# A change to a kernel

A Trainium2 kernel in raw Bass. Each change is traced through the code before it is run; then its result is given, and at the end why.

## The inputs

From the reference program:

~~~python
kernel_name = 'mk_conv_seq_d2_conv_nchw384_r4_236d52'
~~~

The reference program's inputs, by name, type and shape:

~~~text
x: float32 [32, 96, 16, 16]
L0_conv_qkv_w: float32 [96, 288]
L0_conv_qkv_b: float32 [288]
L0_conv_proj_w: float32 [96, 96]
L0_conv_proj_b: float32 [96]
L0_conv_rel_bias: float32 [225, 12]
L0_conv_norm1_g: float32 [96]
L0_conv_norm1_b: float32 [96]
L0_conv_norm2_g: float32 [96]
L0_conv_norm2_b: float32 [96]
L0_conv_fc1_w: float32 [96, 384]
L0_conv_fc1_b: float32 [384]
L0_conv_fc2_w: float32 [384, 96]
L0_conv_fc2_b: float32 [96]
L1_conv_ln_g: float32 [96, 16, 16]
L1_conv_ln_b: float32 [96, 16, 16]
L1_conv_wq_p: float32 [8, 12, 12]
L1_conv_bq_p: float32 [8, 12]
L1_conv_wq_d: float32 [96, 1, 3, 3]
L1_conv_bq_d: float32 [96]
L1_conv_wk_p: float32 [8, 12, 12]
L1_conv_bk_p: float32 [8, 12]
L1_conv_wk_d: float32 [96, 1, 3, 3]
L1_conv_bk_d: float32 [96]
L1_conv_wv_p: float32 [8, 12, 12]
L1_conv_bv_p: float32 [8, 12]
L1_conv_wv_d: float32 [96, 1, 3, 3]
L1_conv_bv_d: float32 [96]
L1_conv_alpha: float32 [8]
L1_conv_w_f: float32 [96, 96]
L1_conv_b_f: float32 [96]
~~~

## The kernel

This version passes the check below. Parts that the changes do not touch are left out, as marked.

~~~python
from contextlib import ExitStack
import numpy as np
import concourse.bass as bass
from concourse import mybir
ALU = mybir.AluOpType
ACT = mybir.ActivationFunctionType
AX_X = mybir.AxisListType.X
F32 = mybir.dt.float32
B, C, H, W = 32, 96, 16, 16
N = H * W
HEADS, HD = 12, 8
WS, SS = 8, 4
WN = WS * WS
GROUP = 4
NG = HEADS // GROUP
PAIRS = 2
HP = HEADS // 2
SC = HEADS * WN
VC = HD + 1
HID = 4 * C
HT = HID // 128
REL = 2 * WS - 1
# ... lines 23 to 28 stand in the diff
PADW = W + 2
SIDE = 3
TAPS = SIDE * SIDE
STACK = SIDE * HC + SIDE + 1
PATCH = (H - 1) * PADW + W
CHUNK = 2 * N
# ... lines 35 to 38 left out
def need(engine, semaphore, count):
    if isinstance(count, int) and count <= 0:
        return
    engine.wait_ge(semaphore, count)
# ... lines 43 to 47 left out
    image_loop(engine, step, tail=2)
    step(B, B // 2, 0)
def image_loop(engine, step, tail=1, lead=1, between=None, start=0):
# ... lines 51 to 68 left out
def fill(nc, free, square, count):
    for _ in range(count):
        nc.tensor.matmul(free, square, square, start=True, stop=True, skip_group_check=True)
def is_image(t, other):
    return isinstance(t, int) and t == other
def build(nc, a):
    ctx = ExitStack()
    with ctx:
        def sb(name, shape, dt=F32):
            return ctx.enter_context(nc.sbuf_tensor(name, shape, dt))
        def sem(name):
            return ctx.enter_context(nc.semaphore(name))
        stream = sb("stream", [C, B * N])
        ident = sb("ident", [128, 128])
        center = sb("center", [C, C])
        average = sb("average", [C, C])
        w = {name: sb(name, shape) for name, shape in (
            ("fc1", [C, HID]), ("fc2", [128, HT, C]), ("fc1_b", [128, HT]), ("fc2_b", [128, C // 32]),
            ("norm2_g", [C, 1]), ("norm2_b", [C, 1]),
# ... lines 88 to 101 stand in the diff
    return ap.rearrange("p (r c) -> p r c", c=width)
def shifted(ap, p):
    rows = grid(ap)
    if p == 0:
        return rows[:, :, SS:SS + WS]
    wrapped = rows[:, :, WS + SS:W]
# ... lines 108 to 110 left out
def weight_loads(a, w):
# ... lines 112 to 128 left out
            (w["point_b"][:, k:k + 1], a[f"L1_conv_b{n}_p"].rearrange("h (c a) -> (h c) a", a=1)),
            (w["taps"][:, k, :], a[f"L1_conv_w{n}_d"].rearrange("c a i j -> c (a i j)")),
            (w["taps_b"][:, k:k + 1], a[f"L1_conv_b{n}_d"].rearrange("(c a) -> c a", a=1)),
        ]
# ... lines 133 to 139 stand in the diff
        return ctx.enter_context(nc.psum_tensor(name, [128, count, 512], F32))
    head_mask = sb("head_mask", [C, GROUP])
    shift_mask = sb("shift_mask", [128, PAIRS, WN])
    rel_rows = sb("rel_rows", [128, WN, HEADS])
    bias = sb("bias", [128, PAIRS, SC])
# ... lines 145 to 148 left out
    b_q = sb("b_q", [C, 1])
    b_k = sb("b_k", [C, 1])
    b_v = sb("b_v", [C, 1])
# ... lines 152 to 157 stand in the diff
    eps = sb("eps", [128, 1])
    rstd = sb("rstd", [128, 2])
    scaled = sb("scaled", [128, 2, C])
    x_now = sb("x_now", [C, 2, N])
    normed = sb("normed", [C, N])
    q_sb = sb("q_sb", [C, N])
    k_blocks = sb("k_blocks", [C, GROUP, N])
# ... lines 165 to 171 left out
    ps_scores = bank("ps_scores", NG)
    ps_probs = bank("ps_probs", 2)
    ps_out = bank("ps_out")
    ps_a = bank("ps_a")
    ps_b = bank("ps_b")
    ps_tokens = ps_a[:, 0, 0:2 * C].rearrange("p (h c) -> p h c", c=C)
    ps_scaled = ps_a[0:C, 0, N:2 * N]
    ps_folded = ps_scores[0:C, 2, 0:3 * C]
    ps_q, ps_k = (ps_scores[0:C, g, GROUP * WN:GROUP * WN + N] for g in range(2))
    ps_v = ps_b[:, 0, 0:2 * C].rearrange("p (w q d) -> p w q d", w=2 * PAIRS, d=HD)
    ps_proj = ps_b[0:C, 0, 0:N]
# ... lines 183 to 188 stand in the diff
    rel_in = sem("rel_in")
    set_up = sem("set_up")
    bias_set = sem("bias_set")
# ... lines 192 to 197 stand in the diff
    stream_in = [sem("stream_in0"), sem("stream_in1")]
    s = {n: sem(n) for n in (
        "tokens_ready", "stats_ready", "spread_ready", "log_ready", "rstd_ready", "scaled_ready", "turned_back", "normed_ready",
        "q_ready", "k_ready", "q_copied", "k_copied", "v_ready", "v_copied",
# ... lines 202 to 207 stand in the diff
    def _(sp):
        def column(name):
            return a[name].rearrange("(c a) -> c a", a=1)
        first = ((center[:, :], a["c_center"]), (w_in[:, :], a["L0_conv_qkv_w"]),
# ... lines 212 to 214 left out
                 (head_mask[:, :], a["c_head_mask"]))
        second = (*((shift_mask[WN * top:WN * (top + 1), left, :], a["c_shift_mask"][WN * left:WN * (left + 1), top])
                    for top in range(2) for left in range(2)), (average[:, :], a["c_average"]),
# ... lines 218 to 223 stand in the diff
            sp.dma_start(x_now[:, par, 0:N - SS * W], image[:, SS * W:N]).then_inc(x_now_in[par], 16)
            sp.dma_start(x_now[:, par, N - SS * W:N], image[:, 0:SS * W]).then_inc(x_now_in[par], 16)
        def load_stream(t):
# ... lines 227 to 229 left out
            at = t * N
            sp.dma_start(stream[:, at:at + N - SS * W], image[:, SS * W:N]).then_inc(stream_in[par], 16)
            sp.dma_start(stream[:, at + N - SS * W:at + N], image[:, 0:SS * W]).then_inc(stream_in[par], 16)
        load(0, 0)
        sp.dma_start(ident[:, :], a["c_ident"]).then_inc(turning_in, 16)
# ... lines 235 to 243 left out
        sp.wait_ge(zeroed_final, 1)
# ... lines 245 to 253 left out
    def _(pool):
        nc.gpsimd.memset(eps[:, :], EPS).then_inc(zeroed, 1)
        table = a["L0_conv_rel_bias"]
        for upper in range(2):
            for y in range(WS):
                runs = bass.AP(table.tensor, y * REL * HEADS, [[HEADS, WS], [REL * HEADS, WS], [1, WS * HEADS]])
                at = upper * WN + y * WS
# ... lines 261 to 268 left out
        nc.gpsimd.memset(w_late["final"][:, :], 0.0).then_inc(zeroed_final, 1)
        pool.wait_ge(rel_in, 16 * 2 * WS)
        pool.wait_ge(second_in, 16 * SECOND)
        for p in range(PAIRS):
            nc.gpsimd.tensor_tensor(bias[:, p, :].rearrange("p (h m) -> p h m", m=WN),
                                    rel_rows[:, ::-1, :].rearrange("p m h -> p h m"),
                                    shift_mask[:, p, :].unsqueeze(1).to_broadcast((128, HEADS, WN)),
                                    ALU.add).then_inc(bias_set, 1)
        def subtract_peak(t, p, par):
            u = t * 2 + p
            pool.wait_ge(s["peak_ready"], u + 1)
            sc = scores[:, par, p, :].rearrange("p (h m) -> p h m", m=WN)
            nc.gpsimd.tensor_tensor(sc, sc, peak[:, par, p, :].unsqueeze(2).to_broadcast((128, HEADS, WN)),
                                    ALU.subtract).then_inc(s["shifted"], 1)
# ... lines 283 to 289 stand in the diff
            act.wait_ge(s["spread_ready"], (t + 1) * 2)
            need(act, s["rstd_ready"], t)
            nc.scalar.activation(log_var[:, :], spread[:, :, 1], ACT.Ln, bias=eps[:, 0:1]).then_inc(s["log_ready"], 1)
            act.wait_ge(s["log_ready"], t + 1)
            need(act, s["scaled_ready"], t * 2)
            nc.scalar.activation(rstd[:, :], log_var[:, :], ACT.Exp, scale=-0.5).then_inc(s["rstd_ready"], 1)
        def scale(t):
            act.wait_ge(s["rstd_ready"], t + 1)
            need(act, s["turned_back"], t)
            for h in range(2):
                nc.scalar.activation(scaled[:, h, :], ps_tokens[:, h, :], ACT.Copy,
                                     scale=rstd[:, h:h + 1]).then_inc(s["scaled_ready"], 1)
        def copy_normed(t):
            act.wait_ge(s["turned_back"], t + 1)
            need(act, s["v_ready"], t)
            for p in range(PAIRS):
                nc.scalar.copy(window_rows(normed[:, p * 2 * WN:(p + 1) * 2 * WN], p),
                               shifted(ps_scaled, p)).then_inc(s["normed_ready"], 1)
# ... lines 308 to 322 left out
        def exponent(t, p, par):
            act.wait_ge(s["shifted"], t * 2 + p + 1)
            nc.scalar.activation(scores[:, par, p, :], scores[:, par, p, :], ACT.Exp).then_inc(s["probs_ready"], 1)
        def copy_turned(t, p):
# ... lines 327 to 329 left out
            nc.scalar.copy(probs_t[:, :], ps_turned).then_inc(s["turned_copied"], 1)
        def copy_ot(t, p, par):
            act.wait_ge(s["ot_ready"], t * 2 + p + 1)
            need(act, s["proj_ready"], t - 1)
            nc.scalar.copy(shifted(out_t[:, par, :], p), window_rows(ps_ot, p)).then_inc(s["ot_copied"], 1)
        nc.scalar.preload_act_table_set("natural_log_exp_and_others")
        act.wait_ge(zeroed, 1)
        def step(t, half, par):
# ... lines 338 to 342 left out
                copy_q(t + 2)
            if real(t + 3):
                inverse_deviation(t + 3)
# ... lines 346 to 351 stand in the diff
                exponent(t + 1, 1, 1 - par)
            if real(t + 3):
# ... lines 354 to 361 stand in the diff
        def set_up_projection():
            dve.wait_ge(second_in, 16 * SECOND)
            dve.wait_ge(pe_set, 4)
            nc.vector.tensor_tensor(b_proj[:, :], ps_out[0:C, 0, 0:1], cols[:, 5:6], ALU.add).then_inc(set_up, 1)
        def measure(t):
            dve.wait_ge(s["tokens_ready"], t + 1)
            need(dve, s["spread_ready"], t * 2)
            for h in range(2):
                nc.vector.bn_stats(token_stats[:, h, :], ps_tokens[:, h, :]).then_inc(s["stats_ready"], 1)
        def await_stats(t):
            need(dve, s["log_ready"], t)
            dve.wait_ge(s["stats_ready"], (t + 1) * 2)
        def gather_spread():
            for h in range(2):
                nc.vector.bn_aggr(spread[:, h, :], token_stats[:, h, :]).then_inc(s["spread_ready"], 1)
# ... lines 377 to 409 left out
        def add_residual(t, half, par):
# ... lines 411 to 413 left out
            nc.vector.scalar_tensor_tensor(out=dst, in0=ps_proj, scalar=b_proj[:, 0:1], in1=dst,
                                           op0=ALU.add, op1=ALU.add).then_inc(s["residual_done"], 1)
        def prepare():
            dve.wait_ge(consts_in, 16 * FIRST)
            nc.vector.tensor_scalar(w_gained[:, :], w_in[:, :], cols[:, 0:1], None, ALU.mult).then_inc(set_up, 1)
            dve.wait_ge(pe_set, 3)
            nc.vector.tensor_tensor(b_q[:, :], ps_out[0:C, 0, 0:1], cols[:, 2:3], ALU.add).then_inc(set_up, 1)
            nc.vector.tensor_tensor(b_k[:, :], ps_out[0:C, 0, 1:2], cols[:, 3:4], ALU.add).then_inc(set_up, 1)
            nc.vector.tensor_tensor(b_v[:, :], ps_out[0:C, 0, 2:3], cols[:, 4:5], ALU.add).then_inc(set_up, 1)
            dve.wait_ge(set_up, 3)
            nc.vector.tensor_scalar(b_q[:, :], b_q[:, :], SCALE, None, ALU.mult).then_inc(set_up, 1)
            dve.wait_ge(folded, 1)
            nc.vector.tensor_copy(w_qkv[:, :], ps_folded).then_inc(centred, 1)
        def step(t, half, par):
            if real(t + 3):
                gather_spread()
            if is_image(t, -3):
                prepare()
            if real(t + 2):
# ... lines 433 to 445 stand in the diff
                measure(t + 4)
# ... lines 447 to 454 stand in the diff
            pe.wait_ge(consts_in, 16 * FIRST)
            for k in range(3):
                nc.tensor.matmul(ps_out[0:C, 0, k:k + 1], w_in[:, k * C:(k + 1) * C], cols[:, 1:2],
                                 start=True, stop=True, skip_group_check=True).then_inc(pe_set, 1)
# ... lines 459 to 462 left out
        def fold_mean():
            pe.wait_ge(set_up, 1)
            nc.tensor.matmul(ps_folded, center[:, :], w_gained[:, :], start=True, stop=True).then_inc(folded, 1)
        def turn_tokens(t, half, par):
            pe.wait_ge(x_now_in[par], (half + 1) * 32)
            need(pe, s["scaled_ready"], t * 2)
            need(pe, s["normed_ready"], t * PAIRS)
            for h in range(2):
                mm = nc.tensor.transpose(ps_tokens[:, h, :], x_now[:, par, h * 128:(h + 1) * 128], ident[0:C, 0:C])
            mm.then_inc(s["tokens_ready"], 1)
        def turn_back(t):
            pe.wait_ge(s["scaled_ready"], (t + 1) * 2)
            for h in range(2):
                mm = nc.tensor.transpose(ps_scaled[:, h * 128:(h + 1) * 128], scaled[:, h, :], ident[:, :])
            mm.then_inc(s["turned_back"], 1)
        def make_q_and_k(t):
# ... lines 479 to 482 left out
            nc.tensor.matmul(ps_q, w_qkv[:, 0:C], normed[:, :], start=True, stop=True,
                             skip_group_check=True).then_inc(s["q_ready"], 1)
            nc.tensor.matmul(ps_k, w_qkv[:, C:2 * C], normed[:, :], start=True, stop=True,
                             skip_group_check=True).then_inc(s["k_ready"], 1)
        def make_v(t):
            need(pe, s["residual_done"], t - 2)
            heads = w_qkv[:, 2 * C:3 * C].rearrange("c (q e d) -> c q e d", e=2, d=HD)
            for window in range(2 * PAIRS):
                for e in range(2):
                    mm = nc.tensor.matmul(ps_v[64 * e:64 * e + 64, window, :, :], normed[:, window * WN:(window + 1) * WN],
                                          heads[:, :, e, :], start=True, stop=True, skip_group_check=True)
            mm.then_inc(s["v_ready"], 1)
        def score(t, p):
# ... lines 496 to 499 left out
            for g in range(NG):
                ch = slice(32 * g, 32 * g + 32)
                for w in range(2):
                    tokens = slice((2 * p + w) * WN, (2 * p + w + 1) * WN)
                    q, k = q_sb[ch, tokens], k_blocks[ch, :, tokens]
                    mm = nc.tensor.matmul(ps_scores[64 * w:64 * w + 64, g, 0:GROUP * WN], q, k, start=True, stop=True,
                                          skip_group_check=True)
            mm.then_inc(s["scores_ready"], 1)
        def turn(t, p, par):
# ... lines 509 to 511 left out
            for q in range(HP):
                mm = nc.tensor.transpose(ps_turned[:, q * 128:(q + 1) * 128],
                                         scores[:, par, p, q * 128:(q + 1) * 128], ident[:, :])
            mm.then_inc(s["turned"], 1)
        def weigh(t, p, par):
# ... lines 517 to 521 left out
            pe.wait_ge(s["turned_copied"], u + 1)
            for q in range(HP):
                for top in range(2):
                    mm = nc.tensor.matmul(ps_out[64 * top:64 * top + 64, 0, q * 2 * VC:(q + 3) * 2 * VC],
# ... lines 526 to 528 left out
            mm.then_inc(s["pv_ready"], 1)
        def turn_heads(t, p):
            u = t * 2 + p
            pe.wait_ge(s["heads_ready"], u + 1)
            nc.tensor.transpose(ps_ot, heads_out[:, :], ident[:, :]).then_inc(s["ot_ready"], 1)
        def project(t, par):
            pe.wait_ge(s["ot_copied"], (t + 1) * 2)
            pe.wait_ge(s["v_copied"], up_to(t + 2) * 2)
# ... lines 537 to 557 stand in the diff
                fill(nc, free, blank[:, :], 10)
            if real(t + 2):
                score(t + 2, 0)
            if is_image(t, -2):
# ... lines 562 to 569 stand in the diff
                turn_back(t + 3)
            if real(t + 2):
                make_v(t + 2)
            if real(t + 1):
                weigh(t + 1, 0, 1 - par)
            if is_image(t, -2):
                fill(nc, free, blank[:, :], 4)
            if real(t + 2):
                score(t + 2, 1)
            if real(t + 4):
                turn_tokens(t + 4, half + 2, par)
            if is_image(t, -3):
                fold_q_k_v()
                fold_mean()
                fill(nc, free, blank[:, :], 6)
            if is_image(t, -2):
# ... lines 586 to 649 stand in the diff
        slice_x(1)
        for g in range(GROUPS):
            for c in range(SLICES):
                join_y(g, c)
            if g + 2 < GROUPS:
                sp.wait_ge(x_in[g % 2], (g // 2 + 1) * PARTS)
                slice_x(g + 2)
# ... lines 657 to 731 stand in the diff
            if g > 0:
                down(g - 1, 2)
            if more:
                for c in range(SLICES):
                    turn_back(g + 1, c)
        for c in range(SLICES):
            down(GROUPS - 1, c)
# ... lines 739 to 823 stand in the diff
            nc.vector.tensor_copy(normed[:, c, :], ps_turn[:, c % 2, :]).then_inc(s["normed_ready"], 1)
        def images(ap):
            return ap.rearrange("p (j n) -> p j n", n=N)
        def add_residual(g, c):
            n, par = g * SLICES + c, g % 2
            dve.wait_ge(s["y_ready"], n + 1)
            dve.wait_ge(x_in[par], (g // 2 + 1) * PARTS)
            need(dve, y_out[par], g // 2 * PARTS)
            y, x, to = images(ps_y[:, n % 2, :]), images(x_sliced[:, par, c, :]), images(y_sliced[:, par, c, :])
            for here, there in ((slice(0, N - SS * W), slice(SS * W, N)), (slice(N - SS * W, N), slice(0, SS * W))):
                nc.vector.scalar_tensor_tensor(out=to[:, :, there], in0=y[:, :, here], scalar=w["fc2_b"][:, c:c + 1],
                                               in1=x[:, :, here], op0=ALU.add, op1=ALU.add).then_inc(s["mixed_ready"], 1)
        def take_moments(g, first, last):
# ... lines 837 to 868 stand in the diff
                take_moments(g - 2, 7, 8)
            if more:
                for c in range(SLICES):
                    copy_normed(g + 1, c)
            if g > 0:
                add_residual(g - 1, 2)
        add_residual(GROUPS - 1, 0)
# ... lines 876 to 889 left out
def channel_attention(nc, ctx, sem, stream, mixed, stats, ident, average, w, stack_ones, out):
    def sb(name, shape, dt=F32):
        return ctx.enter_context(nc.sbuf_tensor(name, shape, dt))
    def bank(name, count=1):
        return ctx.enter_context(nc.psum_tensor(name, [128, count, 512], F32))
# ... lines 895 to 898 left out
    log_var = sb("log_var3", [C, B])
    eps = sb("eps3", [C, 1])
# ... lines 901 to 911 left out
    tokens = sb("tokens", [128, 2, ROUNDS, 128])
# ... lines 913 to 928 left out
    ps_y = ps_y_bank[0:C, 0, 0:N]
# ... lines 930 to 957 left out
    def gather(engine, t, lap, slot, half, landed):
# ... lines 959 to 961 left out
        for i in range(SIDE):
            rows = bass.AP(image.tensor, image.offset + half * TILE_HEADS * HC * PADW * PADW + i * PADW,
# ... lines 964 to 1011 left out
    def _(act):
# ... lines 1013 to 1046 left out
        for place, kind in enumerate((1, 0, 2)):
            act.wait_ge(weights_turned, SIDE * (kind + 1))
            for half in range(ROUNDS):
                rows, heads = slice(64 * half, 64 * half + STACK), slice(half * HALF_C, (half + 1) * HALF_C)
# ... lines 1051 to 1076 left out
    def _(dve):
# ... lines 1078 to 1105 left out
        def copy_tokens(t):
            dve.wait_ge(s["tok_ready"], t + 1)
            need(dve, s["gram_ready"], t)
            nc.vector.tensor_copy(tokens[:, :, :, :], ps_tok).then_inc(s["tok_copied"], 1)
# ... lines 1110 to 1142 left out
        for k in range(3):
            taps = w["taps"][:, k, :].rearrange("p (i j) -> p j i", i=SIDE)
            for half in range(ROUNDS):
                at = 64 * half
# ... lines 1147 to 1172 left out
    def _(pe):
        free = ps_av[0:C, 0:C]
# ... lines 1175 to 1190 left out
        def convolve(t, slot, kind, ps, ready):
            for j in range(SIDE):
                for r in range(ROUNDS):
                    rows = slice(64 * r, 64 * r + STACK)
# ... lines 1195 to 1203 left out
        def turn_tokens(t):
            pe.wait_ge(s["qk_copied"], t + 1)
            need(pe, s["tok_copied"], t)
            for n in range(2):
                for r in range(ROUNDS):
                    mm = nc.tensor.transpose(ps_tok[:, n, r, :], qk_sb[:, r, n * 128:(n + 1) * 128], ident[:, :])
            mm.then_inc(s["tok_ready"], 1)
# ... lines 1211 to 1293 left out
~~~

## The check

Each version is built for the chip and then run in the instruction-level simulator with its race detector on. The run must end, and the outputs must be finite and agree with the reference within bounds. A version can fail by a data race, a semaphore race, a deadlock, NaN or inf, wrong values, a read of memory that it has not written, or a refusal by the build. The simulator fills memory that was never written with NaN and refuses most reads of bytes that still belong to an earlier tile.

## Change 1, to the kernel above

~~~diff
--- before.py
+++ after.py
@@ -23,6 +23,9 @@
 NH2, HC = 8, 12
 HALF_C = C // 2
 TILE_HEADS = 4
+QUARTERS = 4
+SLICES = C // 32
+BLOCKS = 4
 ROUNDS = NH2 // TILE_HEADS
 EPS = 1e-5
 SCALE = HD ** -0.5
@@ -88,14 +91,23 @@
             ("ln_g", [C, N]), ("ln_b", [C, N]),
             ("point", [C, 3, HC]), ("point_b", [C, 3]), ("taps", [C, 3, TAPS]), ("taps_b", [C, 3]),
             ("final", [C, 128]), ("final_b", [C, 1]), ("alpha", [C, 1]))}
+        m = {name: sb(name, shape) for name, shape in (
+            ("fc1_sliced", [128, SLICES, HID]), ("fc1_b_folded", [128, HT]), ("eps2", [128, 1]),
+            ("token_stats2", [128, 2, BLOCKS, 6]), ("spread_mlp", [128, QUARTERS, BLOCKS, 2]),
+            ("log_var2", [128, QUARTERS, BLOCKS]), ("rstd2", [128, QUARTERS, BLOCKS]),
+            ("tokens2", [128, QUARTERS, BLOCKS, C]), ("scaled2", [128, BLOCKS, SLICES, QUARTERS, 32]),
+            ("normed2", [128, SLICES, CHUNK]))}
+        s2 = {n: sem(n + "_2") for n in (
+            "tokens_ready", "stats_ready", "spread_ready", "tokens_copied", "log_ready", "rstd_ready", "scaled_ready",
+            "turned_ready", "normed_ready", "hidden_ready", "gelu_ready", "y_ready", "mixed_ready", "moments_ready")}
         weights_in = sem("weights_in")
         zeroed_final = sem("zeroed_final")
         with ExitStack() as p1:
-            window_attention(nc, p1, a, sem, stream, ident, center, average, w, weights_in, zeroed_final)
+            window_attention(nc, p1, a, sem, stream, ident, center, average, w, m, s2, weights_in, zeroed_final)
         mixed = sb("mixed", [C, B * N])
         stats = sb("stats", [C, B, 6])
         with ExitStack() as p2:
-            mlp(nc, p2, sem, stream, mixed, stats, ident, center, average, w)
+            mlp(nc, p2, sem, stream, mixed, stats, ident, average, w, m, s2)
         with ExitStack() as p3:
             channel_attention(nc, p3, sem, stream, mixed, stats, ident, average, w, a["c_stack_ones"], a["out"])
 def grid(ap, width=W):
@@ -133,7 +145,7 @@
     loads += [(w["alpha"][h * HC:(h + 1) * HC, :],
                a["L1_conv_alpha"][h:h + 1].rearrange("(b a) -> b a", a=1).to_broadcast((HC, 1))) for h in range(NH2)]
     return loads
-def window_attention(nc, ctx, a, sem, stream, ident, center, average, w_late, weights_in, zeroed_final):
+def window_attention(nc, ctx, a, sem, stream, ident, center, average, w_late, m, s2, weights_in, zeroed_final):
     def sb(name, shape, dt=F32):
         return ctx.enter_context(nc.sbuf_tensor(name, shape, dt))
     def bank(name, count=1):
@@ -152,6 +164,7 @@
     b_proj = sb("b_proj", [C, 1])
     blank = sb("blank", [C, C])
     w_gained = sb("w_gained", [C, 3 * C])
+    fc1_gained = sb("fc1_gained", [C, HID])
     token_stats = sb("token_stats", [128, 2, 6])
     spread = sb("spread", [128, 2, 2])
     log_var = sb("log_var", [128, 2])
@@ -183,6 +196,10 @@
     ps_turned = ps_probs.rearrange("p b c -> p (b c)")[:, 0:SC]
     ps_pv = ps_out[:, 0, 0:HEADS * VC].rearrange("p (h c) -> p h c", c=VC)
     ps_ot = ps_out[0:C, 0, 384:512]
+    first_homes = [ps_scores[:, 0, :], ps_scores[:, 1, :], ps_scores[:, 2, :], ps_a[:, 0, :]]
+    ps_fold = [ps_probs[:, c % 2, 0:HID] for c in range(SLICES)]
+    ps_fold_b = ps_a[:, 0, BLOCKS * C:BLOCKS * C + HT]
+    ps_slices = [ps_probs[:, 1 - c % 2, :] for c in range(SLICES)]
     turning_in = sem("turning_in")
     consts_in = sem("consts_in")
     second_in = sem("second_in")
@@ -192,6 +209,11 @@
     pe_set = sem("pe_set")
     folded = sem("folded")
     centred = sem("centred")
+    gained = sem("gained_mlp")
+    fold_ready = sem("fold_ready")
+    fold_copied = sem("fold_copied_mlp")
+    fc1_b_set = sem("fc1_b_set")
+    eps2_set = sem("eps2_set")
     zeroed = sem("zeroed")
     blanked = sem("blanked")
     x_now_in = [sem("x_now_in0"), sem("x_now_in1")]
@@ -202,6 +224,7 @@
         "scores_ready", "biased", "peak_ready", "shifted", "probs_ready", "turned", "turned_copied",
         "pv_ready", "recip_ready", "heads_ready", "ot_ready", "ot_copied", "proj_ready", "residual_done")}
     FIRST, SECOND = 8, 7
+    LATE = 44
     x = a["x"]
     block = ctx.enter_context(nc.Block())
     @block.sync
@@ -218,6 +241,7 @@
                   (w_proj[:, :], a["L0_conv_proj_w"]), (cols[:, 5:6], column("L0_conv_proj_b")))
         assert (len(first), len(second)) == (FIRST, SECOND)
         late = weight_loads(a, w_late)
+        assert len(late) == LATE
         def load(t, par):
             need(sp, s["tokens_ready"], t - 1)
             image = x[bass.ds(t, 1)].rearrange("a c h w -> c (a h w)")
@@ -283,7 +307,10 @@
         def step(t, half, par):
             subtract_peak(t, 0, par)
             subtract_peak(t, 1, par)
+        nc.gpsimd.memset(m["eps2"][:, :], EPS).then_inc(eps2_set, 1)
         image_loop(pool, step)
+        for r in range(QUARTERS):
+            scale_tokens(nc, pool, m, s2, 0, r)
     @block.scalar
     def _(act):
         def inverse_deviation(t):
@@ -346,6 +373,8 @@
                 scale(t + 3)
             if real(t + 1):
                 copy_turned(t + 1, 0)
+            if is_image(t, B - 2):
+                copy_tokens(nc, act, m, s2, 0, by_blocks(first_homes[0]))
             if real(t):
                 copy_ot(t, 1, par)
             if real(t + 1):
@@ -354,8 +383,23 @@
                 copy_normed(t + 3)
             if real(t + 2):
                 copy_v(t + 2, par)
+            if is_image(t, B - 2):
+                copy_tokens(nc, act, m, s2, 1, by_blocks(first_homes[1]))
             if real(t + 1):
                 copy_turned(t + 1, 1)
+            if is_image(t, B - 1):
+                copy_tokens(nc, act, m, s2, 2, by_blocks(first_homes[2]))
+                copy_fold(0)
+                copy_fold(1)
+                copy_tokens(nc, act, m, s2, 3, by_blocks(first_homes[3]))
+                act.wait_ge(eps2_set, 1)
+                token_deviation(nc, act, m, s2, 0)
+                copy_fold(2)
+                copy_tokens(nc, act, m, s2, 4, by_blocks(first_homes[0]))
+                copy_tokens(nc, act, m, s2, 5, by_blocks(first_homes[1]))
+        def copy_fold(c):
+            act.wait_ge(fold_ready, c + 1)
+            nc.scalar.copy(m["fc1_sliced"][:, c, :], ps_fold[c]).then_inc(fold_copied, 1)
         led_image_loop(act, step)
     @block.vector
     def _(dve):
@@ -433,13 +477,28 @@
                 copy_k(t + 2)
             if real(t):
                 weigh_heads(t, 1)
+            if is_image(t, B - 2):
+                measure_tokens(nc, dve, m, s2, 0, by_blocks(first_homes[0]))
             if real(t - 1):
                 add_residual(t - 1, half, par)
+            if is_image(t, B - 2):
+                measure_tokens(nc, dve, m, s2, 1, by_blocks(first_homes[1]))
+            if is_image(t, B - 1):
+                nc.vector.tensor_scalar(fc1_gained[:, :], w_late["fc1"][:, :], w_late["norm2_g"][:, 0:1], None,
+                                        ALU.mult).then_inc(gained, 1)
+                dve.wait_ge(s2["tokens_ready"], QUARTERS)
+                nc.vector.tensor_tensor(m["fc1_b_folded"][:, :], ps_fold_b, w_late["fc1_b"][:, :], ALU.add).then_inc(fc1_b_set, 1)
+                measure_tokens(nc, dve, m, s2, 3, by_blocks(first_homes[3]))
+                measure_tokens(nc, dve, m, s2, 4, by_blocks(first_homes[0]))
+                measure_tokens(nc, dve, m, s2, 5, by_blocks(first_homes[1]))
             if real(t + 2):
                 add_bias(t + 2, 0, par)
                 find_peak(t + 2, 0, par)
             if real(t + 1):
                 weigh_heads(t + 1, 0)
+            if is_image(t, B - 2):
+                dve.wait_ge(weights_in, 16 * LATE)
+                measure_tokens(nc, dve, m, s2, 2, by_blocks(first_homes[2]))
             if real(t + 2):
                 add_bias(t + 2, 1, par)
             if real(t + 4):
@@ -447,8 +506,13 @@
                 await_stats(t + 4)
             if real(t + 2):
                 find_peak(t + 2, 1, par)
+        def copy_slice(c):
+            dve.wait_ge(s2["turned_ready"], c + 1)
+            nc.vector.tensor_copy(m["normed2"][:, c, :], ps_slices[c]).then_inc(s2["normed_ready"], 1)
         nc.vector.memset(blank[:, :], 0.0).then_inc(blanked, 1)
         led_image_loop(dve, step)
+        for c in range(SLICES):
+            copy_slice(c)
     @block.tensor
     def _(pe):
         def fold_q_k_v():
@@ -537,21 +601,48 @@
             if isinstance(t, int):
                 need(pe, s["residual_done"], t)
             nc.tensor.matmul(ps_proj, w_proj[:, :], out_t[:, par, :], start=True, stop=True).then_inc(s["proj_ready"], 1)
+        def turn_first(k):
+            if k == 0:
+                pe.wait_ge(s["biased"], 2 * B)
+                pe.wait_ge(s["normed_ready"], B * PAIRS)
+            need(pe, s2["tokens_copied"], k - QUARTERS + 1)
+            turn_chunk(nc, stream, ident, s2, k, by_blocks(first_homes[k % QUARTERS]))
+        def fold_fc1_b():
+            pe.wait_ge(weights_in, 16 * LATE)
+            for h in range(HT):
+                nc.tensor.matmul(ps_fold_b[:, h:h + 1], w_late["fc1"][:, h * 128:(h + 1) * 128], w_late["norm2_b"][:, :],
+                                 start=True, stop=True, skip_group_check=True)
+        def fold_fc1(c):
+            pe.wait_ge(gained, 1)
+            pe.wait_ge(s["turned_copied"], 2 * B)
+            need(pe, fold_copied, c - 1)
+            for r in range(QUARTERS):
+                mm = nc.tensor.matmul(ps_fold[c][32 * r:32 * r + 32, :], center[:, 32 * c:32 * c + 32], fc1_gained[:, :],
+                                      start=True, stop=True, skip_group_check=True)
+            mm.then_inc(fold_ready, 1)
+        def turn_first_slice(c):
+            pe.wait_ge(s2["scaled_ready"], QUARTERS)
+            pe.wait_ge(fold_copied, SLICES)
+            need(pe, s2["normed_ready"], c - 1)
+            turn_slice(nc, ident, m, s2, c, ps_slices[c])
         def step(t, half, par):
             last = is_image(t, B - 1)
-            free = ps_a[0:C, 0, 0:C] if last else ps_probs[0:C, 0, 0:C]
             if real(t - 1):
                 project(t - 1, 1 - par)
             if real(t):
                 turn_heads(t, 0)
+            if is_image(t, B - 2):
+                turn_first(0)
+                turn_first(1)
             if real(t + 2):
                 make_q_and_k(t + 2)
-            if last:
-                fill(nc, free, blank[:, :], 3)
             if real(t):
                 weigh(t, 1, par)
             if last:
-                fill(nc, free, blank[:, :], 4)
+                fold_fc1_b()
+                turn_first(3)
+                fold_fc1(0)
+                fold_fc1(1)
             if real(t + 1):
                 turn(t + 1, 0, 1 - par)
             if is_image(t, -2):
@@ -562,8 +653,12 @@
                 fold_v()
             if real(t):
                 turn_heads(t, 1)
+            if is_image(t, B - 2):
+                turn_first(2)
             if last:
-                fill(nc, free, blank[:, :], 3)
+                turn_first(4)
+                turn_first(5)
+                fold_fc1(2)
             if is_image(t, -3):
                 fill(nc, free, blank[:, :], 8)
             if real(t + 3):
@@ -586,64 +681,85 @@
                 fill(nc, free, blank[:, :], 6)
             if real(t + 1):
                 turn(t + 1, 1, 1 - par)
+        free = ps_probs[0:C, 0, 0:C]
         pe.wait_ge(blanked, 1)
-        fill(nc, ps_probs[0:C, 0, 0:C], blank[:, :], 10)
+        fill(nc, free, blank[:, :], 10)
         pe.wait_ge(turning_in, 16)
         led_image_loop(pe, step)
-def mlp(nc, ctx, sem, stream, mixed, stats, ident, center, average, w):
-    ROWS4 = 4
-    SLICES = C // 32
-    GROUPS = B * N // (CHUNK * ROWS4)
-    BLOCKS = CHUNK // 128
-    IMAGES = ROWS4 * CHUNK // N
-    PARTS = 16 * ROWS4 * SLICES
+        for c in range(SLICES):
+            turn_first_slice(c)
+def measure_tokens(nc, dve, m, s, k, home):
+    dve.wait_ge(s["tokens_ready"], k + 1)
+    need(dve, s["spread_ready"], k * BLOCKS)
+    for b in range(BLOCKS):
+        nc.vector.bn_stats(m["token_stats2"][:, k % 2, b, :], home[:, b, :]).then_inc(s["stats_ready"], 1)
+    dve.wait_ge(s["stats_ready"], (k + 1) * BLOCKS)
+    need(dve, s["log_ready"], k // QUARTERS)
+    for b in range(BLOCKS):
+        nc.vector.bn_aggr(m["spread_mlp"][:, k % QUARTERS, b, :], m["token_stats2"][:, k % 2, b, :]).then_inc(s["spread_ready"], 1)
+def copy_tokens(nc, act, m, s, k, home):
+    act.wait_ge(s["stats_ready"], (k + 1) * BLOCKS)
+    need(act, s["scaled_ready"], k - QUARTERS + 1)
+    nc.scalar.copy(m["tokens2"][:, k % QUARTERS, :, :], home).then_inc(s["tokens_copied"], 1)
+def token_deviation(nc, act, m, s, g):
+    act.wait_ge(s["spread_ready"], (g + 1) * QUARTERS * BLOCKS)
+    need(act, s["rstd_ready"], g)
+    nc.scalar.activation(m["log_var2"][:, :, :], m["spread_mlp"][:, :, :, 1], ACT.Ln,
+                         bias=m["eps2"][:, 0:1]).then_inc(s["log_ready"], 1)
+    act.wait_ge(s["log_ready"], g + 1)
+    need(act, s["scaled_ready"], g * QUARTERS)
+    nc.scalar.activation(m["rstd2"][:, :, :], m["log_var2"][:, :, :], ACT.Exp, scale=-0.5).then_inc(s["rstd_ready"], 1)
+def scale_tokens(nc, pool, m, s, g, r):
+    pool.wait_ge(s["rstd_ready"], g + 1)
+    pool.wait_ge(s["tokens_copied"], g * QUARTERS + r + 1)
+    need(pool, s["turned_ready"], g * SLICES)
+    nc.gpsimd.tensor_tensor(m["scaled2"][:, :, :, r, :], m["tokens2"][:, r, :, :].rearrange("p b (s c) -> p b s c", c=32),
+                            m["rstd2"][:, r, :].unsqueeze(2).unsqueeze(2).to_broadcast((128, BLOCKS, SLICES, 32)),
+                            ALU.mult).then_inc(s["scaled_ready"], 1)
+def turn_chunk(nc, stream, ident, s, k, home):
+    for b in range(BLOCKS):
+        at = k * CHUNK + b * 128
+        mm = nc.tensor.transpose(home[:, b, :], stream[:, at:at + 128], ident[0:C, 0:C])
+    mm.then_inc(s["tokens_ready"], 1)
+def turn_slice(nc, ident, m, s, c, home):
+    for b in range(BLOCKS):
+        mm = nc.tensor.transpose(home[:, b * 128:(b + 1) * 128],
+                                 m["scaled2"][:, b, c, :, :].rearrange("p r c -> p (r c)"), ident[:, :])
+    mm.then_inc(s["turned_ready"], 1)
+def by_blocks(home):
+    return home[:, 0:BLOCKS * C].rearrange("p (b c) -> p b c", c=C)
+def mlp(nc, ctx, sem, stream, mixed, stats, ident, average, w, m, s2):
+    GROUPS = B * N // (CHUNK * QUARTERS)
+    IMAGES = QUARTERS * CHUNK // N
+    PARTS = 16 * QUARTERS * SLICES
+    s = s2
+    fc1, fc1_b, normed = m["fc1_sliced"], m["fc1_b_folded"], m["normed2"]
     def sb(name, shape, dt=F32):
         return ctx.enter_context(nc.sbuf_tensor(name, shape, dt))
-    fc1_gained = sb("fc1_gained", [C, HID])
-    fc1 = sb("fc1_sliced", [128, SLICES, HID])
-    fc1_b = sb("fc1_b_folded", [128, HT])
-    token_stats = sb("token_stats2", [128, 2, BLOCKS, 6])
-    spread = sb("spread_mlp", [128, ROWS4, BLOCKS, 2])
-    eps = sb("eps2", [128, 1])
-    log_var = sb("log_var2", [128, ROWS4, BLOCKS])
-    rstd = sb("rstd2", [128, ROWS4, BLOCKS])
-    tokens = sb("tokens2", [128, ROWS4, BLOCKS, C])
-    scaled = sb("scaled2", [128, BLOCKS, SLICES, ROWS4, 32])
-    normed = sb("normed2", [128, SLICES, CHUNK])
     x_sliced = sb("x_sliced", [128, 2, SLICES, CHUNK])
     y_sliced = sb("y_sliced", [128, 2, SLICES, CHUNK])
-    hidden = sb("hidden", [128, 2, ROWS4, HT, CHUNK])
-    ps_hidden = ctx.enter_context(nc.psum_tensor("ps_hidden", [128, ROWS4, CHUNK], F32))
+    hidden = sb("hidden", [128, 2, QUARTERS, HT, CHUNK])
+    ps_hidden = ctx.enter_context(nc.psum_tensor("ps_hidden", [128, QUARTERS, CHUNK], F32))
     ps_y = ctx.enter_context(nc.psum_tensor("ps_y", [128, 2, CHUNK], F32))
     ps_turn = ctx.enter_context(nc.psum_tensor("ps_turn", [128, 2, CHUNK], F32))
-    ps_fold = (ps_y[:, 0, 0:HID], ps_y[:, 1, 0:HID], ps_turn[:, 0, 0:HID])
-    ps_fold_b = ps_turn[:, 1, 0:HT]
-    eps_set = sem("eps_set")
-    gained = sem("gained_mlp")
-    folded = sem("folded_mlp")
-    fold_copied = sem("fold_copied_mlp")
-    bias_set = sem("bias_set_mlp")
     x_in = [sem("x_in0"), sem("x_in1")]
     y_out = [sem("y_out0"), sem("y_out1")]
-    s = {n: sem(n + "_2") for n in (
-        "tokens_ready", "stats_ready", "spread_ready", "tokens_copied", "log_ready", "rstd_ready", "scaled_ready", "turned_ready", "normed_ready",
-        "hidden_ready", "gelu_ready", "y_ready", "mixed_ready", "moments_ready")}
     def tokens_home(k):
-        return (ps_hidden[:, k, :] if k < ROWS4 else ps_turn[:, k % 2, :])[:, 0:BLOCKS * C].rearrange("p (b c) -> p b c", c=C)
+        return by_blocks(ps_turn[:, k % 2, :])
     block = ctx.enter_context(nc.Block())
     @block.sync
     def _(sp):
         def slice_x(g):
             need(sp, s["mixed_ready"], (g - 1) * SLICES * 2)
             for c in range(SLICES):
-                for r in range(ROWS4):
-                    at = (g * ROWS4 + r) * CHUNK
+                for r in range(QUARTERS):
+                    at = (g * QUARTERS + r) * CHUNK
                     sp.dma_start(x_sliced[32 * r:32 * r + 32, g % 2, c, :],
                                  stream[32 * c:32 * c + 32, at:at + CHUNK]).then_inc(x_in[g % 2], 16)
         def join_y(g, c):
             sp.wait_ge(s["mixed_ready"], (g * SLICES + c + 1) * 2)
-            for r in range(ROWS4):
-                at = (g * ROWS4 + r) * CHUNK
+            for r in range(QUARTERS):
+                at = (g * QUARTERS + r) * CHUNK
                 sp.dma_start(mixed[32 * c:32 * c + 32, at:at + CHUNK],
                              y_sliced[32 * r:32 * r + 32, g % 2, c, :]).then_inc(y_out[g % 2], 16)
         slice_x(0)
@@ -657,75 +773,51 @@
     @block.tensor
     def _(pe):
         def turn_tokens(k):
-            g, r = k // ROWS4, k % ROWS4
-            if g > 0 and r < 2:
+            g, r = k // QUARTERS, k % QUARTERS
+            if g > 1 and r < 2:
                 pe.wait_ge(s["normed_ready"], g * SLICES)
-            if g > 0 and r > 1:
-                pe.wait_ge(s["tokens_copied"], (g - 1) * ROWS4 + r - 1)
-            home = tokens_home(k)
-            for b in range(BLOCKS):
-                at = k * CHUNK + b * 128
-                mm = nc.tensor.transpose(home[:, b, :], stream[:, at:at + 128], ident[0:C, 0:C])
-            mm.then_inc(s["tokens_ready"], 1)
+            if g > 1 and r > 1:
+                pe.wait_ge(s["tokens_copied"], k - 1)
+            turn_chunk(nc, stream, ident, s, k, tokens_home(k))
         def turn_back(g, c):
-            pe.wait_ge(s["scaled_ready"], (g + 1) * ROWS4)
-            if g == 0:
-                pe.wait_ge(fold_copied, SLICES)
-                pe.wait_ge(bias_set, 1)
-            if c == 2:
-                pe.wait_ge(s["normed_ready"], g * SLICES + 1)
-            for b in range(BLOCKS):
-                mm = nc.tensor.transpose(ps_turn[:, c % 2, b * 128:(b + 1) * 128],
-                                         scaled[:, b, c, :, :].rearrange("p r c -> p (r c)"), ident[:, :])
-            mm.then_inc(s["turned_ready"], 1)
-        def up(g, m):
-            need(pe, s["gelu_ready"], (g * HT + m) * ROWS4)
+            pe.wait_ge(s["scaled_ready"], (g + 1) * QUARTERS)
+            need(pe, s["normed_ready"], g * SLICES + c - 1 if c == 2 else 0)
+            turn_slice(nc, ident, m, s, c, ps_turn[:, c % 2, :])
+        def up(g, part):
+            need(pe, s["gelu_ready"], (g * HT + part) * QUARTERS)
             for c in range(SLICES):
-                if m == 0:
+                if part == 0:
                     pe.wait_ge(s["normed_ready"], g * SLICES + c + 1)
-                for r in range(ROWS4):
+                for r in range(QUARTERS):
                     rows = slice(32 * r, 32 * r + 32)
-                    mm = nc.tensor.matmul(ps_hidden[:, r, :], fc1[rows, c, m * 128:(m + 1) * 128], normed[rows, c, :],
+                    mm = nc.tensor.matmul(ps_hidden[:, r, :], fc1[rows, c, part * 128:(part + 1) * 128], normed[rows, c, :],
                                           start=(c == 0), stop=(c == SLICES - 1))
             mm.then_inc(s["hidden_ready"], 1)
         def down(g, c):
             n = g * SLICES + c
-            pe.wait_ge(s["gelu_ready"], (g + 1) * HT * ROWS4)
+            pe.wait_ge(s["gelu_ready"], (g + 1) * HT * QUARTERS)
             need(pe, s["mixed_ready"], (n - 1) * 2)
             for h in range(HT):
-                for r in range(ROWS4):
+                for r in range(QUARTERS):
                     mm = nc.tensor.matmul(ps_y[32 * r:32 * r + 32, n % 2, :], w["fc2"][:, h, 32 * c:32 * c + 32],
                                           hidden[:, g % 2, r, h, :], start=(h == 0), stop=(h == HT - 1))
             mm.then_inc(s["y_ready"], 1)
-        for k in range(ROWS4):
-            turn_tokens(k)
-        for h in range(HT):
-            mm = nc.tensor.matmul(ps_fold_b[:, h:h + 1], w["fc1"][:, h * 128:(h + 1) * 128], w["norm2_b"][:, :],
-                                  start=True, stop=True, skip_group_check=True)
-        mm.then_inc(folded, 1)
-        pe.wait_ge(gained, 1)
-        for c in range(SLICES):
-            for r in range(ROWS4):
-                mm = nc.tensor.matmul(ps_fold[c][32 * r:32 * r + 32, :], center[:, 32 * c:32 * c + 32], fc1_gained[:, :],
-                                      start=True, stop=True, skip_group_check=True)
-            mm.then_inc(folded, 1)
-        pe.wait_ge(bias_set, 1)
-        fill(nc, ps_turn[0:C, 1, 0:C], average[:, :], 16)
-        for c in range(SLICES):
-            turn_back(0, c)
+        turn_tokens(QUARTERS + 2)
+        turn_tokens(QUARTERS + 3)
         for g in range(GROUPS):
             more = g + 1 < GROUPS
+            later = more and g > 0
             up(g, 0)
-            if more:
-                turn_tokens((g + 1) * ROWS4)
+            if later:
+                turn_tokens((g + 1) * QUARTERS)
             if g > 0:
                 down(g - 1, 0)
-            if more:
-                turn_tokens((g + 1) * ROWS4 + 1)
+            if later:
+                turn_tokens((g + 1) * QUARTERS + 1)
             up(g, 1)
-            if more:
-                turn_tokens((g + 1) * ROWS4 + 2)
-                turn_tokens((g + 1) * ROWS4 + 3)
+            if later:
+                turn_tokens((g + 1) * QUARTERS + 2)
+                turn_tokens((g + 1) * QUARTERS + 3)
             if g > 0:
                 down(g - 1, 1)
             up(g, 2)
@@ -739,85 +831,39 @@
         fill(nc, ps_hidden[0:C, 0, 0:C], average[:, :], 10)
     @block.gpsimd
     def _(pool):
-        nc.gpsimd.memset(eps[:, :], EPS).then_inc(eps_set, 1)
-        def scale(g, r):
-            pool.wait_ge(s["rstd_ready"], ROWS4 + g)
-            pool.wait_ge(s["tokens_copied"], (g - 1) * ROWS4 + r + 1)
-            pool.wait_ge(s["turned_ready"], g * SLICES)
-            nc.gpsimd.tensor_tensor(scaled[:, :, :, r, :], tokens[:, r, :, :].rearrange("p b (s c) -> p b s c", c=32),
-                                    rstd[:, r, :].unsqueeze(2).unsqueeze(2).to_broadcast((128, BLOCKS, SLICES, 32)),
-                                    ALU.mult).then_inc(s["scaled_ready"], 1)
         for g in range(1, GROUPS):
-            for r in range(ROWS4):
-                scale(g, r)
+            for r in range(QUARTERS):
+                scale_tokens(nc, pool, m, s, g, r)
     @block.scalar
     def _(act):
-        def first_scale(r):
-            act.wait_ge(s["spread_ready"], (r + 1) * BLOCKS)
-            nc.scalar.activation(log_var[:, r, :], spread[:, r, :, 1], ACT.Ln, bias=eps[:, 0:1]).then_inc(s["log_ready"], 1)
-            act.wait_ge(s["log_ready"], r + 1)
-            nc.scalar.activation(rstd[:, r, :], log_var[:, r, :], ACT.Exp, scale=-0.5).then_inc(s["rstd_ready"], 1)
-            act.wait_ge(s["rstd_ready"], r + 1)
-            home = tokens_home(r)
-            for b in range(BLOCKS):
-                mm = nc.scalar.activation(scaled[:, b, :, r, :], home[:, b, :].rearrange("p (s c) -> p s c", c=32), ACT.Copy,
-                                          scale=rstd[:, r, b:b + 1])
-            mm.then_inc(s["scaled_ready"], 1)
-        def copy_tokens(k):
-            act.wait_ge(s["stats_ready"], (k + 1) * BLOCKS)
-            need(act, s["scaled_ready"], k // ROWS4 * ROWS4)
-            nc.scalar.copy(tokens[:, k % ROWS4, :, :], tokens_home(k)).then_inc(s["tokens_copied"], 1)
-        def inverse_deviation(g):
-            nc.scalar.preload_act_table_set("natural_log_exp_and_others")
-            act.wait_ge(s["spread_ready"], (g + 1) * ROWS4 * BLOCKS)
-            act.wait_ge(s["rstd_ready"], ROWS4 + g - 1)
-            nc.scalar.activation(log_var[:, :, :], spread[:, :, :, 1], ACT.Ln, bias=eps[:, 0:1]).then_inc(s["log_ready"], 1)
-            act.wait_ge(s["log_ready"], ROWS4 + g)
-            act.wait_ge(s["scaled_ready"], g * ROWS4)
-            nc.scalar.activation(rstd[:, :, :], log_var[:, :, :], ACT.Exp, scale=-0.5).then_inc(s["rstd_ready"], 1)
-            nc.scalar.preload_act_table_set("gelu_and_others")
-        def gelu(g, m):
-            act.wait_ge(s["hidden_ready"], g * HT + m + 1)
+        def gelu(g, part):
+            act.wait_ge(s["hidden_ready"], g * HT + part + 1)
             need(act, s["y_ready"], (g - 1) * SLICES)
-            for r in range(ROWS4):
-                nc.scalar.activation(hidden[:, g % 2, r, m, :], ps_hidden[:, r, :], ACT.Gelu,
-                                     bias=fc1_b[:, m:m + 1]).then_inc(s["gelu_ready"], 1)
-        nc.scalar.preload_act_table_set("natural_log_exp_and_others")
-        for c in range(SLICES):
-            act.wait_ge(folded, c + 2)
-            nc.scalar.copy(fc1[:, c, :], ps_fold[c]).then_inc(fold_copied, 1)
-        act.wait_ge(eps_set, 1)
-        for r in range(ROWS4):
-            first_scale(r)
+            for r in range(QUARTERS):
+                nc.scalar.activation(hidden[:, g % 2, r, part, :], ps_hidden[:, r, :], ACT.Gelu,
+                                     bias=fc1_b[:, part:part + 1]).then_inc(s["gelu_ready"], 1)
+        copy_tokens(nc, act, m, s, QUARTERS + 2, tokens_home(QUARTERS + 2))
+        copy_tokens(nc, act, m, s, QUARTERS + 3, tokens_home(QUARTERS + 3))
+        token_deviation(nc, act, m, s, 1)
         nc.scalar.preload_act_table_set("gelu_and_others")
-        act.wait_ge(bias_set, 1)
         for g in range(GROUPS):
-            more = g + 1 < GROUPS
+            later = 0 < g < GROUPS - 1
             gelu(g, 0)
-            if more:
-                copy_tokens((g + 1) * ROWS4)
-                copy_tokens((g + 1) * ROWS4 + 1)
+            if later:
+                for r in range(2):
+                    copy_tokens(nc, act, m, s, (g + 1) * QUARTERS + r, tokens_home(r))
             gelu(g, 1)
-            if more:
-                copy_tokens((g + 1) * ROWS4 + 2)
-                copy_tokens((g + 1) * ROWS4 + 3)
-                inverse_deviation(g + 1)
+            if later:
+                for r in range(2, QUARTERS):
+                    copy_tokens(nc, act, m, s, (g + 1) * QUARTERS + r, tokens_home(r))
+                nc.scalar.preload_act_table_set("natural_log_exp_and_others")
+                token_deviation(nc, act, m, s, g + 1)
+                nc.scalar.preload_act_table_set("gelu_and_others")
             gelu(g, 2)
     @block.vector
     def _(dve):
         def measure(k):
-            home = tokens_home(k)
-            dve.wait_ge(s["tokens_ready"], k + 1)
-            need(dve, s["spread_ready"], k * BLOCKS)
-            for b in range(BLOCKS):
-                nc.vector.bn_stats(token_stats[:, k % 2, b, :], home[:, b, :]).then_inc(s["stats_ready"], 1)
-            dve.wait_ge(s["stats_ready"], (k + 1) * BLOCKS)
-            if k // ROWS4 == 1:
-                dve.wait_ge(s["log_ready"], ROWS4)
-            if k // ROWS4 > 1:
-                dve.wait_ge(s["log_ready"], ROWS4 + k // ROWS4 - 1)
-            for b in range(BLOCKS):
-                nc.vector.bn_aggr(spread[:, k % ROWS4, b, :], token_stats[:, k % 2, b, :]).then_inc(s["spread_ready"], 1)
+            measure_tokens(nc, dve, m, s, k, tokens_home(k))
         def copy_normed(g, c):
             dve.wait_ge(s["turned_ready"], g * SLICES + c + 1)
             need(dve, s["hidden_ready"], g * HT)
@@ -837,32 +883,26 @@
             dve.wait_ge(y_out[g % 2], (g // 2 + 1) * PARTS)
             for j in range(g * IMAGES + first, g * IMAGES + last):
                 nc.vector.bn_stats(stats[:, j, :], mixed[:, j * N:(j + 1) * N]).then_inc(s["moments_ready"], 1)
-        nc.vector.tensor_scalar(fc1_gained[:, :], w["fc1"][:, :], w["norm2_g"][:, 0:1], None, ALU.mult).then_inc(gained, 1)
-        for k in range(ROWS4):
-            measure(k)
-            if k == 0:
-                dve.wait_ge(folded, 1)
-                nc.vector.tensor_tensor(fc1_b[:, :], ps_fold_b, w["fc1_b"][:, :], ALU.add).then_inc(bias_set, 1)
-        for c in range(SLICES):
-            copy_normed(0, c)
+        measure(QUARTERS + 2)
+        measure(QUARTERS + 3)
         for g in range(GROUPS):
             more = g + 1 < GROUPS
-            if more:
-                measure((g + 1) * ROWS4)
+            if 0 < g < GROUPS - 1:
+                measure((g + 1) * QUARTERS)
             if g > 1:
                 take_moments(g - 2, 0, 3)
-            if more:
-                measure((g + 1) * ROWS4 + 1)
+            if 0 < g < GROUPS - 1:
+                measure((g + 1) * QUARTERS + 1)
             if g > 0:
                 add_residual(g - 1, 0)
             if g > 1:
                 take_moments(g - 2, 3, 4)
-            if more:
-                measure((g + 1) * ROWS4 + 2)
+            if 0 < g < GROUPS - 1:
+                measure((g + 1) * QUARTERS + 2)
             if g > 1:
                 take_moments(g - 2, 4, 7)
-            if more:
-                measure((g + 1) * ROWS4 + 3)
+            if 0 < g < GROUPS - 1:
+                measure((g + 1) * QUARTERS + 3)
             if g > 0:
                 add_residual(g - 1, 1)
             if g > 1:
~~~

### Trace

1. The hunks in order.
- Constants `QUARTERS`, `SLICES`, `BLOCKS` = 4, 3, 4 become global.
- `build`: `m` (SBUF for the MLP) and `s2` (semaphores) are made before phase 1.
- `window_attention`: adds `fc1_gained`, the PSUM views `first_homes` (ps_scores 0-2, ps_a), `ps_fold`, `ps_slices` (ps_probs) and `ps_fold_b` (ps_a columns 384-386), and five semaphores. `LATE = 44` is asserted.
- Pool: `eps2` memset, and four `scale_tokens` after its loop.
- ACT, DVE, PE: work on chunks 0-5 and the fc1 fold go into steps B-2 and B-1. Three slices follow the loop.
- Helpers are shared, and `mlp` loses its prologue and starts at chunks 6 and 7.

2. Space and names. `m` takes per partition 4608 + 12 + 4 + 192 + 128 + 64 + 64 + 6144 + 6144 + 6144 = 23504 bytes. It now lives through all phases. In phase 2 the big items are stream 32768, mixed 32768, x and y 24576, hidden 49152: about 159 KiB with `m`, against about 208 KiB usable. Phase 3's total cannot be formed, but there the 72 KiB of x, y and hidden are gone. In `pe`, `free` is assigned before `led_image_loop` calls `step`. The `m` parameters of `up` and `gelu` became `part`, so `m` stays the dictionary.

3. Do the static tests fire? `is_image(t, B - 2)` needs an int. The loop body of `image_loop` is left out. `real(t + 4)` must turn false at t = B-4, so the int tail of the led loop has to reach back beyond B-2. The printed conditions are consistent with that.

4. Could `turn_first(0)` overwrite live ps_scores? It waits `s["biased"], 2 * B`. The last `add_bias`, for image B-1, is at DVE step B-3, and PE's turn is at step B-2. The homes cover columns 0-383 and so also part of `ps_q`/`ps_k` at 256-511. Those are copied into `q_sb` and `k_blocks`, which `score` reads, and `biased` follows the scores. The exact waits of `score` are left out. No later `score` or `make_q_and_k` is real at B-2 or B-1.

5. ps_a: `pe.wait_ge(s["normed_ready"], B * PAIRS)` comes after the last read of `ps_scaled`. It also follows the `scale` reads of `ps_tokens`, since turning back requires them. The last `copy_normed` is at step B-4. Chunk 3's 384 columns end where `ps_fold_b` begins.

6. `fold_fc1_b` precedes `turn_first(3)` on PE. Does DVE read it safely? DVE waits `s2["tokens_ready"], QUARTERS`, whose fourth increment is on chunk 3's last transpose. The Trainium skill's TensorE page states that matmuls start and complete in program order, so the three fold columns have landed. A later transpose clears only accumulate bits, not data. PE does not write ps_a again in this phase, so DVE meets no bank conflict there. ACT's copy of chunk 3 waits `stats_ready` 16, after DVE's reads.

7. Weights: DVE waits `16 * LATE` at B-2, before reading fc1, norm2_g and fc1_b at B-1. PE waits the same in `fold_fc1_b`. The SP lines that issue those loads are left out. The printed `load` depends only on `tokens_ready`, which does not depend on B-2.

8. Step B-2 as a chain. PE: project(B-3), turn_heads(·,0), chunks 0 and 1, weigh(·,1), turn(B-1,0), turn_heads(·,1), chunk 2, weigh(B-1,0), turn(B-1,1). DVE: weigh_heads(·,1), measure 0, residual B-3, measure 1, weigh_heads(B-1,0), weights, measure 2. ACT's copy 0 needs `stats_ready` 4 and copy 1 needs 8. PE asks for no `tokens_copied` until chunk 4. Each wait points to something earlier in the chain.

9. Step B-1. PE: project(B-2), turn_heads(B-1,0), weigh(B-1,1), fold bias, chunk 3, folds 0 and 1, turn_heads(B-1,1), chunks 4 and 5, fold 2. Can PE and ACT hold each other? ACT's `copy_ot(B-1,1)` needs turn_heads(B-1,1), behind folds 0 and 1. Those need `gained` and `turned_copied` 2B, and `fold_copied` counts -1 and 0 are skipped. `gained` comes on DVE after residual B-2 and before it waits for chunk 3. ACT's `copy_turned(B-1,1)` was in step B-2. No cycle.

10. Then ACT copies chunk 2, folds 0 and 1, chunk 3, and runs `token_deviation(0)` at `spread_ready` 16. DVE's measure 4 waits `log_ready` 1 before `bn_aggr` rewrites `spread_mlp` row 0; the Ln that read it has finished. Chunk 4 rewrites home 0 at `tokens_copied` 1 and chunk 5 home 1 at 2. Each copy itself waited for the statistics, so both readers are done.

11. `copy_tokens(4)` rewrites tokens2 row 0. `need(act, s["scaled_ready"], k - QUARTERS + 1)` is 1, meaning Pool has finished row 0; chunk 5 waits for 2. Pool finishes its image loop without needing copies 4 or 5, and its four scales need `rstd_ready` 1 and `tokens_copied` 1-4, all given before copy 4. All operands are SBUF, legal for GpSimd. `eps2_set` is waited for by ACT.

12. ps_probs: folds use banks 0, 1, 0. Fold 2 waits `fold_copied` 1. Slices use banks 1, 0, 1 after `fold_copied` 3 and `scaled_ready` 4, and slice 2 waits `normed_ready` 1. DVE's `copy_slice` thus reads one bank while PE writes the other. Step B's project(B-1) and its residual precede the slices and need nothing from them.

13. `mlp` start: counts carry over as tokens_ready 6, tokens_copied 6, spread_ready 24, scaled 4, turned 3, normed 3. Chunks 6 and 7 use fresh ps_turn banks. Copy 6 needs scaled 3, copy 7 needs 4. `token_deviation(1)` waits spread 32, rstd 1, log 2, scaled 4. The Ln/Exp set loaded in phase 1 is still active, and the Gelu set is loaded afterwards.

14. Group 1: `turn_back` waits scaled 8, which implies chunks 6 and 7 were copied. c = 2 waits normed 4, that is, slice 0 of group 1. Pool's second `scale_tokens` waits turned 3, so scaled2 is free. `copy_normed(1, c)` waits hidden 3 before rewriting `normed2`.

15. A middle trip, g = 1 preparing group 2: chunk 8 waits normed 6, chunk 10 waits tokens_copied 9 (chunk 8 copied), chunk 11 waits 10. Copy 8 waits scaled 5, and measure 8 waits log 2. `token_deviation(2)` needs rstd 2 and scaled 8. The last trip, g = 3, makes no new chunks; Pool's range stops at 3. The removed waits on `bias_set` and `fold_copied` concern bytes now written before the phase boundary.

16. Weighing: each moved read has a writer and a count. The riskiest access is chunk 4 overwriting ps_scores bank 0, closed by `need(pe, s2["tokens_copied"], k - QUARTERS + 1)` together with copy's wait on `stats_ready`. What remains open is the unprinted SP order, the asserted 44, and the phase 3 space total. The forecast is a pass.

Verdict before the run: it passes the check (chance of passing: 85 in 100).

### Result

The version passed the check.

## Why change 1 passed

A near version failed with a data race:

~~~text
PsumBankConflict: PSUM bank conflict (core 0): DVE READ(ps_a) and the earlier PE WRITE(ps_a) both use PSUM bank 6, partitions 0-31, and nothing orders them: the earlier instruction is PE instruction #2146 and engine DVE is only synchronized with PE instructions through #2142.
Prior Instruction I-2073 :  PE Matmult out=[dt.float32@ps_a_set+288:[[512, 128], [1, 96]]] in=[dt.float32@ident_set:[[128, 96], [1, 96]], dt.float32@stream_set+1920:[[8192, 96], [1, 128]]] start_tensor_calc=True stop_tensor_calc=True is_transpose=True tile_size=(128, 128) tile_position=(0, 0)  update:S[tokens_ready_2]++1
[cut]
~~~

From that version to this one:

~~~diff
--- before.py
+++ after.py
@@ -211,5 +211,4 @@
     centred = sem("centred")
     gained = sem("gained_mlp")
-    fold_b_ready = sem("fold_b_ready")
     fold_ready = sem("fold_ready")
     fold_copied = sem("fold_copied_mlp")
@@ -488,5 +487,5 @@
                 nc.vector.tensor_scalar(fc1_gained[:, :], w_late["fc1"][:, :], w_late["norm2_g"][:, 0:1], None,
                                         ALU.mult).then_inc(gained, 1)
-                dve.wait_ge(fold_b_ready, 1)
+                dve.wait_ge(s2["tokens_ready"], QUARTERS)
                 nc.vector.tensor_tensor(m["fc1_b_folded"][:, :], ps_fold_b, w_late["fc1_b"][:, :], ALU.add).then_inc(fc1_b_set, 1)
                 measure_tokens(nc, dve, m, s2, 3, by_blocks(first_homes[3]))
@@ -612,7 +611,6 @@
             pe.wait_ge(weights_in, 16 * LATE)
             for h in range(HT):
-                mm = nc.tensor.matmul(ps_fold_b[:, h:h + 1], w_late["fc1"][:, h * 128:(h + 1) * 128], w_late["norm2_b"][:, :],
-                                      start=True, stop=True, skip_group_check=True)
-            mm.then_inc(fold_b_ready, 1)
+                nc.tensor.matmul(ps_fold_b[:, h:h + 1], w_late["fc1"][:, h * 128:(h + 1) * 128], w_late["norm2_b"][:, :],
+                                 start=True, stop=True, skip_group_check=True)
         def fold_fc1(c):
             pe.wait_ge(gained, 1)
~~~

The place that could most easily have broken is `ps_a`, where two things share one bank in step B-1: the three bias columns `ps_fold_b` (columns 384 to 386) and chunk 3's tokens in `first_homes[3]` (columns 0 to 383). PE issues `fold_fc1_b()` and right after it `turn_first(3)`, both writing that bank, while DVE reads `ps_fold_b`. Disjoint columns do not help: the PSUM page's rule is that two engines must be kept apart by bank and quadrant, not by address.

The line that holds is `dve.wait_ge(s2["tokens_ready"], QUARTERS)`. The fourth increment of `tokens_ready` sits on chunk 3's last transpose, and matmuls complete in program order, so at that point both the fold and all four transposes are done.

The near version waited on `fold_b_ready`, attached to the last fold matmul. DVE could then read while chunk 3's transposes were still writing. The message shows this: DVE READ of `ps_a` against a PE write with `is_transpose=True`, output at `ps_a_set+288` (chunk 3's last block), source `stream_set+1920`, updating `tokens_ready_2`; DVE was synchronized only through PE instruction #2142, the writer being #2146, four later, which fits the four transposes after the fold.

On a chip. No chip run of this version is shown, and a pass in the simulator leaves that open.

The trace in hindsight. The forecast was right. Step 6 decided it: it named the shared bank, the wait on `QUARTERS` and the in-order completion, and concluded that DVE "meets no bank conflict there", which the near version's run bears out. Its claim that PE does not write `ps_a` again in this phase holds: chunks 4 and 5 use `first_homes[0]` and `first_homes[1]`, the folds and slices use `ps_probs`.

Step 16 ranked chunk 4's overwrite of the first scores bank as the riskiest access; the near version broke at the step 6 place instead.

Steps 3, 4 and 7 rested partly on left-out lines (the loop tail, the waits of `score`, the SP loads). The pass settles these for the simulator, along with the asserted 44 and the phase 3 space.

To carry over. When a small PSUM result shares a bank with a later PE write, check that the reader on another engine waits for the last PE write to that bank which can run beside the read, not merely for the write of its own columns.
